# A change to a kernel

A Trainium2 kernel in raw Bass. Each change is traced through the code before it is run; then its result is given, and at the end why.

## The inputs

The reference program's inputs, by name, type and shape:

~~~text
L0_attn_hidden_states: float32 [8, 256, 256]
L0_attn_in_proj_w: float32 [4640, 256]
L0_attn_z_bias: float32 [256]
L0_attn_conv_w: float32 [4352, 4]
L0_attn_conv_b: float32 [4352]
L0_attn_D: float32 [32]
L0_attn_out_proj_w: float32 [256, 256]
L0_attn_norm1_w: float32 [256]
L0_attn_norm2_w: float32 [256]
L0_attn_gate_w: float32 [1024, 256]
L0_attn_up_w: float32 [1024, 256]
L0_attn_down_w: float32 [256, 1024]
L0_ffn_W: float32 [256, 256]
L0_ffn_gate_w: float32 [8, 256]
L0_ffn_A: float32 [8, 16, 256]
L0_ffn_B: float32 [8, 256, 16]
L1_attn_Wq: float32 [256, 256]
L1_attn_bq: float32 [256]
L1_attn_Wk: float32 [256, 256]
L1_attn_bk: float32 [256]
L1_attn_Wv: float32 [256, 256]
L1_attn_bv: float32 [256]
L1_attn_Wo: float32 [256, 256]
L1_attn_bo: float32 [256]
L1_ffn_router_w: float32 [64, 256]
L1_ffn_router_bias: float32 [64]
L1_ffn_gate_w: float32 [64, 64, 256]
L1_ffn_up_w: float32 [64, 64, 256]
L1_ffn_down_w: float32 [64, 256, 64]
L1_ffn_sh_gate_w: float32 [2, 256, 256]
L1_ffn_sh_up_w: float32 [2, 256, 256]
L1_ffn_sh_down_w: float32 [2, 256, 256]
~~~

## The kernel

This version passes the check below. Parts that the changes do not touch are left out, as marked.

~~~python
from contextlib import ExitStack
import concourse.bass as bass
from concourse import mybir
ALU = mybir.AluOpType
ACT = mybir.ActivationFunctionType
AX = mybir.AxisListType
F32 = mybir.dt.float32
BF16 = mybir.dt.bfloat16
U32 = mybir.dt.uint32
P = 128
D = 256
DC = D // P
SEQ = 256
# ... lines 14 to 17 left out
SEQS = GROUP // SEQ
EPS = 1e-5
HEADS = 32
STATE = 64
# ... lines 22 to 29 left out
TRI = 3 * P
# ... lines 31 to 33 left out
AHEADS = 16
DK = D // AHEADS
APAIRS = SEQS * AHEADS // 2
# ... lines 37 to 41 left out
LANES = P // TOPK
EG = P // CAP
EGROUPS = E1 // EG
class BankPlan:
# ... lines 46 to 49 left out
    def use(self, key, bank, r=0):
        if (key, r) in self.place:
            raise ValueError(f"{key} has its bank already")
        self.place[key, r] = (bank, self.count[bank])
        self.bank_of[key] = bank
        self.count[bank] += 1
    def __getitem__(self, key):
        return self.banks[self.bank_of[key]]
    def of(self, key, r):
        return self.banks[self.place[key, r][0]]
    def before(self, key, r):
        b, n = self.place[key, r]
        return self.drained_sems[b], self.base[b] + n + 1
    def full(self, key, r):
        b, n = self.place[key, r]
        return self.full_sems[b], self.base[b] + n + 1
    def drained(self, key, r):
        b, n = self.place[key, r]
        return self.drained_sems[b], self.base[b] + n + 2
    def fills(self, key, r=None):
        return self.full_sems[self.bank_of[key] if r is None else self.place[key, r][0]]
    def drains(self, key, r=None):
        return self.drained_sems[self.bank_of[key] if r is None else self.place[key, r][0]]
class Signal:
    def __init__(self, sem, per):
        self.sem, self.per = sem, per
    def at(self, r, n):
        return r * self.per + n
def sandwich(nc, A, out):
    with ExitStack() as ctx:
# ... lines 80 to 85 left out
        def settle(eng):
            eng.sem_inc(settled, 1)
# ... lines 88 to 92 left out
        full = [sem(f"bank_full{i}") for i in range(8)]
        drained = [sem(f"bank_drained{i}") for i in range(8)]
# ... lines 95 to 135 left out
        x1 = sb("x1", [P, TILES, D])
# ... lines 137 to 139 left out
        mv = sb("mv", [P, TILES, 2])
# ... lines 141 to 158 left out
        prT = [turned_p[:, 2 * i:2 * i + 2, :] for i in range(2)] + [dec[:, 2 * i:2 * i + 2, :] for i in range(3)] \
# ... lines 160 to 191 left out
        table = sb("table", [P, 3, EGROUPS])
# ... lines 193 to 204 left out
        qT = [hf[:, 2:4, :], hf[:, 4:6, :]]
        kT = [sz, yg]
# ... lines 207 to 218 left out
        before = sb("before", [P, TILES + 1, E1], BF16)
# ... lines 220 to 228 left out
        SHARED = [(0, 0), (1, 0), (0, 1), (1, 1)]
# ... lines 230 to 238 left out
        plan = BankPlan(banks, full, drained)
        for j in range(2):
            plan.use(("T", "mix", j), 6 + j, -1)
        for r in range(ROUNDS):
# ... lines 243 to 256 left out
            if r > 0:
                plan.use("R", 6, r - 1)
                plan.use(("SG", SHARED[0]), 7, r - 1)
# ... lines 260 to 264 left out
            for g, (p, b) in enumerate(steps):
# ... lines 266 to 270 left out
            if r > 0:
                plan.use(("SU", SHARED[0]), 1, r - 1)
            for j in range(2):
                plan.use(("T", "ffn", j), 2 + j, r)
            for f in range(FF // P):
                plan.use(("G", f), 4 + f % 2, r)
                plan.use(("U", f), f % 2, r)
            if r > 0:
                for n, gj in enumerate(SHARED[1:]):
                    plan.use(("SG", gj), 6, r - 1)
                    plan.use(("SU", gj), 7, r - 1)
                    if n == 0:
                        plan.use("pos", 6, r - 1)
                plan.use("table", 7, r - 1)
                for j in range(2):
                    plan.use(("SD", j), 6 + j, r - 1)
            for j in range(2):
                plan.use(("F", j), 2 + j, r)
            for j in range(2):
# ... lines 290 to 300 left out
            for c in range(DC):
                plan.use(("Q", c, 0), 6 * c, r)
                plan.use(("K", c, 0), 6 * c + 1, r)
            plan.use(("V", 0), 2, r)
            plan.use(("T", "att", 1), 0, r)
            plan.use(("V", 1), 6, r)
# ... lines 307 to 313 stand in the diff
                plan.use(("K", c, 1), 1 - c, r)
            for f in range(APAIRS // 2):
# ... lines 316 to 331 left out
        for g, j in SHARED:
            plan.use(("SG", (g, j)), g, LAST)
# ... lines 334 to 341 left out
        H = [slice(0, 2), slice(2, 4)]
# ... lines 343 to 358 left out
        u_ready = signal("u_ready", 8)
# ... lines 360 to 423 left out
        ot = [home[:, s, :] for home in (tmp, xin, xf, x1) for s in range(4)]
# ... lines 425 to 464 left out
        def load_experts(sp, p):
            for g in (2 * p, 2 * p + 1):
                sp.dma_start(egu[g], A["w_egu"][:, :, g * EG:(g + 1) * EG, :]).then_inc(e_in[p], 16)
                rows = slice(g % 2 * F1, g % 2 * F1 + F1)
# ... lines 469 to 489 left out
        def tail_tensor(pe):
# ... lines 491 to 500 left out
            def gate_up(p):
# ... lines 502 to 504 left out
                for i in range(2):
                    for e in range(EG):
                        rows = slice(CAP * e, CAP * (e + 1))
# ... lines 508 to 515 left out
            def down(p):
# ... lines 517 to 519 left out
                for e in range(EG):
                    rows = slice(CAP * e, CAP * (e + 1))
# ... lines 522 to 551 left out
            for q, tiles in enumerate(sum_sets):
# ... lines 553 to 555 left out
                for i in tiles:
                    acc = sum_of[i]
                    pe.wait_ge(yk_in[i], 16)
                    for b in range(TOPK):
                        rows = slice(LANES * b, LANES * (b + 1))
# ... lines 561 to 848 left out
        def transposes(pe, stage, n, src, j, r):
# ... lines 850 to 852 left out
            else:
                pe.wait_ge(u_ready.sem, u_ready.at(r, 2 * n - 1 + j))
# ... lines 855 to 859 left out
            mm.then_inc(plan.fills(key, r), 1)
        def transposes_by_chunks(pe, stage, n, src, j, r):
            pe.wait_ge(u_ready.sem, u_ready.at(r, 2 * n - 1 + j))
            for c in range(DC):
# ... lines 864 to 868 left out
                mm.then_inc(plan.fills(key, r), 1)
        def linear(pe, key, w, cols, r):
# ... lines 871 to 874 left out
            mm.then_inc(plan.fills(key), 1)
        def first_linears(pe, stage, parts, r, turned_round):
            for j in range(2):
                pe.wait_ge(*plan.drained(("T", stage, j), turned_round))
                tokens = slice(j * HALF, (j + 1) * HALF)
                for key, w, cols in parts:
# ... lines 881 to 886 left out
                    if j == 1:
                        mm.then_inc(plan.fills(key), 1)
# ... lines 889 to 896 left out
        def pair_banks(key):
            return both_cb[plan.bank_of[key] // 2 - 1]
        def diagonals_apart(x):
            return x.rearrange("p (b n) -> p b n", n=P)[:, 0:3:2, :]
        @block.tensor
        def _(pe):
# ... lines 903 to 916 left out
            def multiply_zeros(key, n, r):
                pe.wait_ge(*plan.before(key, r))
                for i in range(n):
                    mm = pe.matmul(plan.of(key, r)[:, :], zeros_bf[:, :], zeros_wide, start=True, stop=True)
                    if i == n - 2:
                        mm.then_inc(plan.fills(key, r), 1)
                mm.then_inc(plan.drains(key, r), 1)
            def route(j, d):
# ... lines 925 to 927 left out
                for i in range(2):
                    t = 2 * j + i
                    for k in range(DC):
                        mm = pe.matmul(plan.of(key, d)[:, i * E1:(i + 1) * E1], uT_moe[:, k, t * P:(t + 1) * P],
                                       w_rt[:, k, :], start=k == 0, stop=k == DC - 1)
                mm.then_inc(plan.fills(key, d), 1)
            def route_all(d):
# ... lines 935 to 937 left out
                for t in range(TILES):
                    for k in range(DC):
# ... lines 940 to 947 stand in the diff
                        for k in range(DC):
                            mm = pe.matmul(plan.of(key, d)[:, i * HALF:(i + 1) * HALF],
                                           w_sgu[:, k, o + i * P:o + (i + 1) * P],
                                           uT_moe[:, k, j * HALF:(j + 1) * HALF],
                                           start=k == 0, stop=k == DC - 1)
                    mm.then_inc(plan.fills(key, d), 1)
            def shared_down(j, d, tiles=(0, 1)):
                key = ("SD", j)
                if tiles[0] == 0:
                    for g in range(SHF // P // 2):
                        pe.wait_ge(*plan.drained(("SU", (g, j)), d))
                    pe.wait_ge(*plan.before(key, d))
                for i in tiles:
                    t = 2 * j + i
                    for f in range(SHF // P):
                        mm = pe.matmul(plan.of(key, d)[:, i * D:(i + 1) * D], shared[:, f, t * P:(t + 1) * P],
                                       w_sdn[:, f, :], start=f == 0, stop=f == SHF // P - 1)
                if tiles[-1] == 1:
                    mm.then_inc(plan.fills(key, d), 1)
            def positions(d):
# ... lines 968 to 974 left out
                mm.then_inc(plan.fills("pos"), 1)
            def last_positions(j):
# ... lines 977 to 979 left out
                for i in range(2):
                    t = 2 * j + i
                    rows = plan.of(key, LAST)[:, i * E1:(i + 1) * E1]
# ... lines 983 to 986 left out
                mm.then_inc(plan.fills(key, LAST), 1)
            def add_to_table(d):
                pe.wait_ge(*plan.before("table", d))
# ... lines 990 to 995 left out
                mm.then_inc(plan.fills("table"), 1)
            def add_last_rows():
                pe.wait_ge(*plan.before("table", LAST))
# ... lines 999 to 1006 left out
                mm.then_inc(plan.fills("table", LAST), 1)
# ... lines 1008 to 1012 left out
            for r in range(ROUNDS):
# ... lines 1014 to 1025 left out
                mm.then_inc(plan.fills("cumT"), 1)
# ... lines 1027 to 1030 left out
                for c in range(DC):
# ... lines 1032 to 1036 left out
                    mm.then_inc(plan.fills(("XT", c)), 1)
# ... lines 1038 to 1040 left out
                def products(n):
                    p, b, e = uses[n]
                    rows = slice(e * STATE, (e + 1) * STATE)
# ... lines 1044 to 1052 left out
                def add_y(p, b):
                    pe.wait_ge(*plan.drained(("CB", p, b), r))
                    ns = [2 * step_of[i, b] + e for i in (p - 1, p) for e in range(2)]
                    for i in range(2):
                        for n in ns:
# ... lines 1058 to 1065 left out
                            else:
                                pe.matmul(y[:, o + P:o + SEQ], x_block(2 * b + 1, q, hq),
                                          s[:, SEQ:TRI], start=False, stop=True,
                                          skip_group_check=True).then_inc(y_added.sem, 1)
                def states_times_queries(g):
# ... lines 1071 to 1076 left out
                    mm.then_inc(plan.fills(("CB", p, b)), 1)
                for p in range(PAIRS):
# ... lines 1079 to 1110 left out
                    if p == 0:
                        for c in range(DC):
                            pe.wait_ge(*plan.before(("Y", c), r))
                            pe.matmul(plan[("Y", c)][:, :], zeros_bf[:, :], zeros_wide, start=True,
                                      stop=False, skip_group_check=True).then_inc(plan.fills(("Y", c)), 1)
# ... lines 1116 to 1118 left out
                def project_out(c, j):
                    for i in range(2):
                        t = 2 * j + i
                        mm = pe.matmul(plan[("O", j)][:, i * D:(i + 1) * D], yg[:, c, t * P:(t + 1) * P],
                                       w_out[:, c, :], start=c == 0 and i == 0, stop=c == DC - 1,
                                       skip_group_check=True)
                    if c == DC - 1:
                        mm.then_inc(plan.fills(("O", j)), 1)
# ... lines 1127 to 1133 left out
                if r > 0:
                    shared_hidden(*SHARED[0], r - 1)
# ... lines 1136 to 1138 left out
                    transposes(pe, "ffn", 1, u, j, r)
                pe.wait_ge(w_sem["ffn"], 48)
                first_linears(pe, "ffn", [(("G", 0), w_gu, slice(0, P)), (("U", 0), w_gu, slice(FF, FF + P))],
# ... lines 1142 to 1148 stand in the diff
                        linear(pe, ("G", f), w_gu, slice(f * P, (f + 1) * P), r)
                        linear(pe, ("U", f), w_gu, slice(FF + f * P, FF + (f + 1) * P), r)
                for j in range(2):
# ... lines 1152 to 1159 left out
                    mm.then_inc(plan.fills(("F", j)), 1)
                pe.wait_ge(w_sem["lora"], 32)
                for j in range(2):
                    if r > 0:
                        if j == 0:
                            add_to_table(r - 1)
                        else:
                            shared_down(0, r - 1, (0,))
                    elif j == 1:
                        multiply_zeros(("zeros_lora", 0), 12, r)
                    transposes_by_chunks(pe, "lora", 2, u, j, r)
                    for k in range(DC):
                        pe.wait_ge(*plan.drained(("T", "lora", j, k), r))
                        for t in (2 * j, 2 * j + 1):
                            if k == 0:
                                pe.wait_ge(*plan.before(("L", t), r))
                            mm = pe.matmul(plan[("L", t)][:, 0:LW], uT[:, k, t * P:(t + 1) * P],
                                           w_lora[:, k, :], start=k == 0, stop=k == DC - 1)
                            if k == DC - 1:
                                mm.then_inc(plan.fills(("L", t)), 1)
                for j in range(2):
                    pe.wait_ge(hw_ready.sem, hw_ready.at(r, j + 1))
                    for t in (2 * j, 2 * j + 1):
                        pe.wait_ge(*plan.before(("LT", t), r))
                        pe.transpose(plan[("LT", t)][:, 0:P], hw[:, t, :], ident[:, :])\
                            .then_inc(plan.fills(("LT", t)), 1)
                    for t in (2 * j, 2 * j + 1):
                        pe.wait_ge(*plan.drained(("LT", t), r))
                        pe.matmul(plan[("L", t)][:, 0:D], hwT[:, t * P:(t + 1) * P], w_lb[:, :],
                                  start=False, stop=True, skip_group_check=True).then_inc(lora_added.sem, 1)
# ... lines 1190 to 1196 left out
                def queries_or_keys(name, c, j):
                    key, cols = (name, c, j), slice(j * HALF, (j + 1) * HALF)
                    pe.wait_ge(*plan.before(key, r))
                    for k in range(DC):
                        mm = pe.matmul(plan.of(key, r)[:, cols], w_att[:, k, "QK".index(name), c * P:(c + 1) * P],
                                       uT[:, k, cols], start=k == 0, stop=k == DC - 1)
                    mm.then_inc(plan.fills(key), 1)
                transposes_by_chunks(pe, "att", 3, u, 0, r)
                for k in range(DC):
                    pe.wait_ge(*plan.drained(("T", "att", 0, k), r))
                    for c in range(DC):
                        for name in "QK":
# ... lines 1209 to 1214 left out
                            if k == DC - 1:
                                mm.then_inc(plan.fills(key, r), 1)
                def values(j):
# ... lines 1218 to 1223 left out
                    mm.then_inc(plan.fills(("V", j)), 1)
                def scores(n, k):
                    if n is not None:
                        b, c, e, heads = of_pair(n)
                        o = b * SEQ
                        pe.wait_ge(*plan.drained(("Q", c, b), r))
                        pe.wait_ge(*plan.drained(("K", c, b), r))
                        S = pair_banks(("S", n))
                        pe.wait_ge(*plan.before(("S", n), r))
                        for part in range(P // HKEYS):
                            for i, (h, rows) in enumerate(heads):
                                pe.matmul(of_key_part(S[:, i, :], part), mask_rows[rows, part, :],
                                          mask_keys[rows, :].unsqueeze(1).broadcast_to([HKEYS, 2, HKEYS]),
                                          start=part == 0, stop=False, skip_group_check=True)
# ... lines 1238 to 1269 stand in the diff
                    for i in range(2):
                        mm = pe.transpose(plan[("NM", q)][:, i * P:(i + 1) * P], nmax[:, q % 2, i, :], ident[:, :])
                    mm.then_inc(plan.fills(("NM", q)), 1)
                def add_o(four, parts=(0, 1)):
# ... lines 1274 to 1277 left out
                    for i in parts:
                        for k in (2 * four, 2 * four + 1):
                            b, c, e, heads = of_pair(k)
                            for x, (h, rows) in enumerate(heads):
                                o = plan[key][rows, 0:SEQ]
                                probs = prT[k % 6][:, x, :]
                                v = v_pad[:, 2 * b + i, h // 2, h % 2, :]
                                if i == 0:
                                    pe.matmul(o.rearrange("p (a n) -> p a n", n=P), v, diagonals_apart(probs),
                                              start=True, stop=False, skip_group_check=True)
                                else:
                                    mm = pe.matmul(o[:, P:SEQ], v, probs[:, P:SEQ], start=False, stop=True,
                                                   skip_group_check=True)
                    if parts[-1] == 1:
                        mm.then_inc(plan.fills(key), 1)
                def project_o(j, parts=(0, 1)):
# ... lines 1294 to 1303 left out
                                           w_att[:, c, 3, :], start=c == 0 and r < LAST, stop=c == DC - 1)
                    if parts[-1] == 1:
                        mm.then_inc(plan.fills(("W", j)), 1)
# ... lines 1307 to 1325 stand in the diff
                        queries_or_keys(*fillers[n])
                    if n == 17:
                        project_o(0)
# ... lines 1329 to 1334 left out
                if r < LAST:
# ... lines 1336 to 1340 left out
                    continue
                add_o(3, (1,))
                turn_maxima(3)
# ... lines 1344 to 1375 left out
        def _(act):
            act.wait_ge(consts_in, 160)
            def turned(stage, j, r, scale=None):
# ... lines 1379 to 1388 left out
                ins.then_inc(plan.drains(key, r), 1)
            def turned_by_chunks(stage, j, r):
                for c in range(DC):
                    key = ("T", stage, j, c)
                    act.wait_ge(*plan.full(key, r))
                    act.activation(uT[:, c, j * HALF:(j + 1) * HALF], plan.of(key, r)[:, 0:HALF], ACT.Copy)\
                        .then_inc(plan.drains(key, r), 1)
            def softplus(r):
# ... lines 1397 to 1399 left out
                act.activation(sp_b[:, :], sp_a[:, :], ACT.Exp, scale=-1.0).then_inc(exp_dt.sem, 1)
                act.wait_ge(exp_dt.sem, exp_dt.at(r, 1))
                act.activation(sp_a[:, :], sp_b[:, :], ACT.Ln, bias=1.0).then_inc(dt_log.sem, 1)
            def gated(gk, uk, i, r, d):
                seq = ffn_steps(r)
                f = seq[i][2]
                act.wait_ge(*plan.full((gk, f), d))
# ... lines 1407 to 1409 left out
                act.activation(sg[:, i % 2, :], plan.of((gk, f), d)[:, :], ACT.Silu)\
                    .then_inc(plan.drains((gk, f), d), 1)
            def shared_sum(j, d):
                key = ("SD", j)
                act.wait_ge(*plan.full(key, d))
                act.activation(tmp[:, H[j], :], plan.of(key, d)[:, :]
                               .rearrange("p (t d) -> p t d", t=2), ACT.Copy).then_inc(plan.drains(key, d), 1)
            def expert_exp(d):
                act.wait_ge(top_ready.sem, top_ready.at(d, 1))
                act.activation(wk_moe[:, :, :], lk[:, :, :], ACT.Exp).then_inc(top_exp.sem, 1)
# ... lines 1420 to 1425 left out
            for r in range(ROUNDS):
# ... lines 1427 to 1447 left out
                act.activation(cum_tok[:, :, :], plan["cumT"][:, 0:TILES * HEADS]
                               .rearrange("p (t h) -> p t h", t=TILES), ACT.Copy)\
                                   .then_inc(plan.drains("cumT"), 1)
                for c in range(DC):
                    key = ("Z", c)
                    act.wait_ge(*plan.full(key, r))
                    act.activation(sz[:, c, :], plan[key][:, :], ACT.Silu, bias=chan[:, c, 0:1])\
                        .then_inc(plan.drains(key), 1)
# ... lines 1456 to 1458 left out
                for c in range(DC):
# ... lines 1460 to 1465 left out
                    ins.then_inc(plan.drains(("XT", c)), 1)
# ... lines 1467 to 1506 left out
                for i, (gk, uk, f) in enumerate(ffn_steps(r)):
                    gated(gk, uk, i, r, r if gk == "G" else r - 1)
                if r > 0:
                    expert_exp(r - 1)
                else:
                    act.activation(sm[:, 0:1], chan[:, 0, 0:1], ACT.Exp)
                for j in range(2):
                    turned_by_chunks("lora", j, r)
                    if j == 1:
                        act.wait_ge(lora_top.sem, lora_top.at(r, 1))
                        act.activation(wk[:, H[0], 0:2], wk[:, H[0], 0:2], ACT.Exp).then_inc(lora_exp.sem, 1)
# ... lines 1518 to 1520 left out
                            .then_inc(lora_lg.sem, 1)
                for j in range(2):
# ... lines 1523 to 1534 stand in the diff
                    for e in range(2):
                        if name == "Q":
                            ins = act.activation(qT[e][:, c, cols], plan.of(key, r)[:, cols], ACT.Identity,
                                                 bias=qbias[:, c, e:e + 1], scale=parity[:, 6 + e:7 + e])
                        else:
                            ins = act.activation(kT[e][:, c, cols], plan.of(key, r)[:, cols], ACT.Identity,
                                                 bias=kbias[:, c, e:e + 1], scale=parity[:, 4 + e:5 + e])
                    ins.then_inc(plan.drains(key), 1)
                turned_by_chunks("att", 0, r)
                if r > 0:
                    shared_sum(1, r - 1)
                for c in range(DC):
                    for name in "QK":
                        keep_queries_or_keys(name, c, 0)
# ... lines 1549 to 1559 stand in the diff
                        turned("mix", k - 13, r, 2)
                if r < LAST:
                    softplus(r + 1)
                else:
                    act.wait_ge(norm_shift, 1)
                    for t in range(2):
                        ins = act.activation(xf[:, t, :], x1[:, t, :], ACT.Identity, bias=sm[:, t:t + 1],
                                             scale=rs[:, t:t + 1])
                    ins.then_inc(u_ready.sem, 1)
                turned("moe", 0, r)
            def shared_silu(g, j):
                act.wait_ge(*plan.full(("SG", (g, j)), LAST))
                if j == 1:
                    act.wait_ge(*plan.drained(("SU", (g, 0)), LAST))
                act.activation(sg[:, g, :], plan.of(("SG", (g, j)), LAST)[:, :], ACT.Silu)\
                    .then_inc(plan.drains(("SG", (g, j)), LAST), 1)
            def kept_logits(j):
                key = ("R", j)
                act.wait_ge(ids_ready, j + 1)
                act.activation(lgt[:, H[j], :], plan.of(key, LAST)[:, 0:2 * E1].rearrange("p (t e) -> p t e", t=2),
                               ACT.Copy).then_inc(plan.drains(key, LAST), 1)
# ... lines 1581 to 1590 left out
        def _(pool):
# ... lines 1592 to 1600 left out
            pool.memset(table[:, :, :], 0.0).then_inc(pads_zero, 1)
# ... lines 1602 to 1623 left out
            for r in range(ROUNDS):
                for g in range(2 * PAIRS):
                    pool.wait_ge(crow_in[g % CROWS], (r * (2 * PAIRS // CROWS) + g // CROWS) * 16 + 16)
                    settle(pool)
                    for e in range(2):
                        diagonal = crow[g % CROWS][:, e, :].rearrange("p (b l) -> p b l", l=P)[:, 0:3:2, :]
                        if steps[g][1] == 0:
# ... lines 1631 to 1633 left out
                            continue
# ... lines 1635 to 1637 left out
                    if g % 2 == 0 and p in shared_taps:
# ... lines 1639 to 1641 left out
                        settle(pool)
                        x = bc[:, p % 3, 0, :].rearrange("p (b l) -> p b l", b=SEQS)[:, :, TAPS - 1:SEQ]
                        pool.tensor_tensor(x, x, first_product, ALU.add).then_inc(b_conv_sum.sem, 1)
                    if g % 2 == 1 and 2 <= p < PAIRS - 1:
                        pool.wait_ge(tap3.sem, tap3.at(r, p - 1))
                        pool.wait_ge(*plan.drained(("BC", p, 1), r))
                        settle(pool)
                        x = bc[:, p % 3, 1, :].rearrange("p (b l) -> p b l", b=SEQS)[:, :, TAPS - 1:SEQ]
# ... lines 1650 to 1658 stand in the diff
                att = len(POWERS) - 4
                for n in range(att):
                    power(n + 1, POWERS[n], r)
# ... lines 1662 to 1692 left out
        def _(dve):
# ... lines 1694 to 1751 left out
            def tap(r, s, chunks, taps_done):
# ... lines 1753 to 1758 left out
                for n, (key, dst, j) in enumerate(chunks):
# ... lines 1760 to 1767 left out
                    else:
                        ins.then_inc(plan.drains(key), 1)
            def tap_and_drain(r, s, key, dst, j):
# ... lines 1771 to 1773 left out
                dve.scalar_tensor_tensor(d, x, conv_w[:, j, TAPS - 1 - s:TAPS - s], d, ALU.mult, ALU.add)\
                    .then_inc(plan.drains(key), 1)
            last_tap = [0]
            def sum_dt(r):
# ... lines 1778 to 1780 left out
                dve.scalar_tensor_tensor(sp_b[:, :], dt, 0.0, sp_a[:, :], ALU.max, ALU.add)\
                    .then_inc(plan.drains("dt"), 1)
# ... lines 1783 to 1790 left out
            def shared_gate(g, j, sg_at, d):
                dve.wait_ge(*plan.drained(("SG", (g, j)), d))
                key = ("SU", (g, j))
                dve.wait_ge(*plan.full(key, d))
                dve.tensor_tensor(
                    shared[:, 2 * g:2 * g + 2, j * HALF:(j + 1) * HALF],
                    sg[:, sg_at, :].rearrange("p (f n) -> p f n", f=2),
                    plan.of(key, d)[:, :].rearrange("p (f n) -> p f n", f=2), ALU.mult).then_inc(plan.drains(key, d), 1)
# ... lines 1799 to 1903 left out
            def add_rows(d):
                dve.wait_ge(*plan.full("table", d))
                dve.tensor_tensor(table[:, :, :], table[:, :, :],
                                  plan["table"][:, 0:3 * EGROUPS].rearrange("p (h g) -> p h g", h=3),
                                  ALU.add).then_inc(plan.drains("table"), 1)
                dve.wait_ge(*plan.drained("table", d))
# ... lines 1910 to 1919 left out
            for r in range(ROUNDS):
                norms = [0]
                def ask(variance, cols):
                    norms[0] += 1
                    dve.tensor_scalar(ve[:, cols], variance, EPS, None, ALU.add).then_inc(var_ready.sem, 1)
                def answered():
                    dve.wait_ge(rstd_ready.sem, rstd_ready.at(r, norms[0]))
                def inv_std(variance, cols):
                    ask(variance, cols)
                    answered()
# ... lines 1930 to 1938 left out
                def moments(srcs, cols):
                    row_stats(srcs, cols)
                    row_moments(cols)
                def norm(srcs, dst, cols):
                    moments(srcs, cols)
                    inv_std(mv[:, cols, 1], cols)
                    return normed(srcs, dst, cols)
                def normed(srcs, dst, cols):
                    for t, s in zip(range(cols.start, cols.stop), srcs):
                        ins = dve.tensor_scalar(dst[:, t, :], s, mv[:, t, 0:1], rs[:, t:t + 1],
                                                ALU.subtract, ALU.mult)
                    return ins
# ... lines 1951 to 1962 left out
                def take_shift(j, stage):
                    dve.wait_ge(u_ready.sem, u_ready.at(r, 2 * stage + j + 1))
# ... lines 1965 to 1967 left out
                def tiles(x, cols):
                    return [x[:, t, :] for t in range(cols.start, cols.stop)]
# ... lines 1970 to 1976 left out
                def output(c, cols, added):
# ... lines 1978 to 1980 left out
                    if cols.stop == GROUP:
                        ins.then_inc(plan.drains(("Y", c)), 1)
# ... lines 1983 to 2000 left out
                for g in range(2 * PAIRS):
# ... lines 2002 to 2014 left out
                    dve.tensor_tensor(sc[g % 4], dec[:, d:d + 2, :], both_cb[g % 2][:, :, 0:TRI],
                                      ALU.mult).then_inc(plan.drains(("CB", p, b)), 1)
# ... lines 2017 to 2023 left out
                for j in range(2):
                    dve.wait_ge(*plan.full(("O", j), r))
                    dve.tensor_tensor(half_of(h1, j), plan[("O", j)][:, :], half_of(hn, j), ALU.add)\
                        .then_inc(plan.drains(("O", j)), 1)
                for j in range(2):
                    dve.wait_ge(sumsq.sem, sumsq.at(r, 2 * j + 2))
                    inv_std(sm[:, H[j]], H[j])
                    for t in (2 * j, 2 * j + 1):
                        ins = dve.tensor_scalar(u[:, t, :], h1[:, t, :], rs[:, t:t + 1], None, ALU.mult)
                    ins.then_inc(u_ready.sem, 1)
                def gate(f, sg_at):
                    dve.wait_ge(*plan.drained(("G", f), r))
                    dve.wait_ge(*plan.full(("U", f), r))
                    dve.tensor_tensor(hf[:, f, :], sg[:, sg_at, :], plan[("U", f)][:, :], ALU.mult)\
                        .then_inc(plan.drains(("U", f)), 1)
# ... lines 2039 to 2045 stand in the diff
                    if r > 0 and i == 0:
                        routed_experts(ALL, r - 1)
# ... lines 2048 to 2066 left out
                for j in range(2):
                    dve.wait_ge(*plan.full(("F", j), r))
                    dve.tensor_tensor(half_of(h1, j), plan[("F", j)][:, :], half_of(h1, j), ALU.add)\
                        .then_inc(plan.drains(("F", j)), 1)
                    dve.wait_ge(*plan.drained(("F", j), r))
                    moments(tiles(h1, H[j]), H[j])
                    inv_std(mv[:, H[j], 1], H[j])
# ... lines 2074 to 2080 stand in the diff
                    dve.wait_ge(lora_lg.sem, lora_lg.at(r, 2 * j + 2))
                    settle(dve)
                    for t in (2 * j, 2 * j + 1):
                        ins = dve.max(mx[:, t, :], lg0[:, t, :])
                    link(ins)
                    settle(dve)
# ... lines 2087 to 2115 left out
                def low_rank_sum(j):
                    answered()
                    for t in (2 * j, 2 * j + 1):
                        dve.scalar_tensor_tensor(x1[:, t, :], plan[("L", t)][:, 0:D], rs[:, t:t + 1], x1[:, t, :],
                                                 ALU.mult, ALU.add).then_inc(plan.drains(("L", t)), 1)
                    for t in (2 * j, 2 * j + 1):
                        dve.wait_ge(*plan.drained(("L", t), r))
                    add_shift(j)
                    moments(tiles(x1, H[j]), H[j])
                    ask(mv[:, H[j], 1], H[j])
                dve.wait_ge(lora_added.sem, lora_added.at(r, 2))
                moments(low_rank_rows(0), H[0])
                ask(mv[:, H[0], 1], H[0])
                low_rank_sum(0)
                dve.wait_ge(lora_added.sem, lora_added.at(r, 4))
                row_stats(low_rank_rows(1), H[1])
                answered()
                normed(tiles(x1, H[0]), u, H[0]).then_inc(u_ready.sem, 1)
                row_moments(H[1])
                ask(mv[:, H[1], 1], H[1])
# ... lines 2136 to 2138 left out
                answered()
                normed(tiles(x1, H[1]), u, H[1]).then_inc(u_ready.sem, 1)
                by_head = att_rows[:, 0, :].rearrange("p (h d) -> p h d", d=DK)
                def keep_values(j):
# ... lines 2143 to 2147 left out
                    ins.then_inc(plan.drains(("V", j)), 1)
                def attended(j):
                    dve.wait_ge(*plan.full(("W", j), r))
                    dve.tensor_tensor(h1[:, H[j], :],
                                      plan[("W", j)][:, :].rearrange("p (t d) -> p t d", t=2),
                                      att_rows[:, 1, :].unsqueeze(1).broadcast_to([P, 2, D]),
                                      ALU.add).then_inc(plan.drains(("W", j)), 1)
# ... lines 2155 to 2165 left out
                def routed_norm(j):
# ... lines 2167 to 2170 left out
                    normed(tiles(x1, H[j]), xf, H[j]).then_inc(u_ready.sem, 1)
                def maxima(n):
                    b, c, e, heads = of_pair(n)
                    dve.wait_ge(*plan.full(("S", n), r))
                    S = pair_banks(("S", n))
# ... lines 2176 to 2179 left out
                    ins.then_inc(plan.drains(("S", n)), 1)
                def keep_maxima(q):
# ... lines 2182 to 2187 left out
                    ins.then_inc(plan.drains(("NM", q)), 1)
                def output_rows(f):
# ... lines 2190 to 2195 left out
                    dve.transpose(flat, plan[key][:, 0:SEQ]).then_inc(plan.drains(key), 1)
# ... lines 2197 to 2208 left out
                for n in range(APAIRS):
                    if n >= 10 and n % 2 == 0:
                        outputs(n // 2 - 5)
# ... lines 2212 to 2218 stand in the diff
                if r == LAST:
                    break
                outputs(3)
# ... lines 2222 to 2256 left out
            def last_residual(j):
                powers(j + 1)
                add_scaled(j, projected(j), x1).then_inc(plan.drains(("W", j)), 1)
# ... lines 2260 to 2269 left out
            dve.wait_ge(u_ready.sem, u_ready.at(LAST, 7))
            normed(tiles(x1, H[1]), xf, H[1]).then_inc(u_ready.sem, 1)
# ... lines 2272 to 2278 left out
def _layouts(np, i):
# ... lines 2280 to 2289 left out
    heads = [4 * (4 * (p // 8) + 2 * (p % 2) + e) + p % 8 // 2 for p in range(16) for e in range(2)]
# ... lines 2291 to 2295 left out
    rows = np.zeros((128, 3, 4, 4), f)
# ... lines 2297 to 2349 left out
~~~

## The check

Each version is built for the chip and then run in the instruction-level simulator with its race detector on. The run must end, and the outputs must be finite and agree with the reference within bounds. A version can fail by a data race, a semaphore race, a deadlock, NaN or inf, wrong values, a read of memory that it has not written, or a refusal by the build. The simulator fills memory that was never written with NaN and refuses most reads of bytes that still belong to an earlier tile.

## Change 1, to the kernel above

~~~diff
--- before.py
+++ after.py
@@ -307,7 +307,8 @@
             for k in range(APAIRS):
                 plan.use(("S", k), 4 if k in (0, 2) else (6, 2)[k % 2], r)
             for k in range(APAIRS):
-                plan.use(("ST", k), 2 if k > 11 and k % 2 == 0 else 4, r)
+                for x in range(2):
+                    plan.use(("ST", k, x), (2 if k > 11 and k % 2 == 0 else 4) + x, r)
             plan.use(("NM", 0), 1, r)
             for c in range(DC):
                 plan.use(("Q", c, 1), c, r)
@@ -940,8 +941,12 @@
                         mm = pe.matmul(plan.of("R", d)[:, t * E1:(t + 1) * E1], uT_moe[:, k, t * P:(t + 1) * P],
                                        w_rt[:, k, :], start=k == 0, stop=k == DC - 1)
                 mm.then_inc(plan.fills("R", d), 1)
-            def shared_hidden(g, j, d):
+            def shared_up(g, j, d):
+                shared_hidden(g, j, d, ("SU",))
+            def shared_hidden(g, j, d, names=("SG", "SU")):
                 for name, o in (("SG", 2 * g * P), ("SU", SHF + 2 * g * P)):
+                    if name not in names:
+                        continue
                     key = (name, (g, j))
                     pe.wait_ge(*plan.before(key, d))
                     for i in range(2):
@@ -1142,7 +1147,7 @@
                               r, r)
                 for gk, uk, f in ffn_steps(r)[1 if r == 0 else 2:]:
                     if gk == "SG":
-                        shared_hidden(*f, r - 1)
+                        shared_hidden(*f, r - 1, ("SG", "SU") if f != SHARED[3] else ("SG",))
                         if f == SHARED[1]:
                             positions(r - 1)
                     else:
@@ -1168,6 +1173,8 @@
                     elif j == 1:
                         multiply_zeros(("zeros_lora", 0), 12, r)
                     transposes_by_chunks(pe, "lora", 2, u, j, r)
+                    if r > 0 and j == 0:
+                        shared_up(1, 1, r - 1)
                     for k in range(DC):
                         pe.wait_ge(*plan.drained(("T", "lora", j, k), r))
                         for t in (2 * j, 2 * j + 1):
@@ -1238,32 +1245,34 @@
                     if k is not None:
                         bt, ct, et, heads_t = of_pair(k)
                         ot = bt * SEQ
-                        ST = pair_banks(("ST", k))
                         pe.wait_ge(*plan.drained(("NM", k // 4), r))
-                        pe.wait_ge(*plan.before(("ST", k), r))
-                    for half_of_keys in range(2):
-                        if n is not None:
-                            for i, (h, rows) in enumerate(heads):
-                                qh, kh = qT[e][rows, c, o:o + SEQ], kT[e][rows, c, o:o + SEQ]
-                                if half_of_keys == 0:
-                                    pe.matmul(S[:, i, 0:P], qh[:, 0:P], kh[:, 0:P], start=False, stop=False,
-                                              skip_group_check=True)
-                                else:
-                                    mm = pe.matmul(S[:, i, P:TRI], qh[:, P:SEQ], kh[:, 0:SEQ], start=False,
-                                                   stop=True, skip_group_check=True)
-                            if half_of_keys == 1:
-                                mm.then_inc(plan.fills(("S", n)), 1)
-                        if k is not None:
-                            for i, (h, rows) in enumerate(heads_t):
-                                qh, kh = qT[et][rows, ct, ot:ot + SEQ], kT[et][rows, ct, ot:ot + SEQ]
-                                if half_of_keys == 0:
-                                    pe.matmul(diagonals_apart(ST[:, i, :]), kh[:, 0:P], qh[:, 0:SEQ], start=True,
-                                              stop=False, skip_group_check=True)
-                                else:
-                                    mm = pe.matmul(ST[:, i, P:SEQ], kh[:, P:SEQ], qh[:, P:SEQ], start=False,
-                                                   stop=True, skip_group_check=True)
-                            if half_of_keys == 1:
-                                mm.then_inc(plan.fills(("ST", k)), 1)
+                    def part_of_scores(i, part):
+                        h, rows = heads[i]
+                        qh, kh = qT[e][rows, c, o:o + SEQ], kT[e][rows, c, o:o + SEQ]
+                        if part == 0:
+                            return pe.matmul(S[:, i, 0:P], qh[:, 0:P], kh[:, 0:P], start=False, stop=False,
+                                             skip_group_check=True)
+                        return pe.matmul(S[:, i, P:TRI], qh[:, P:SEQ], kh[:, 0:SEQ], start=False, stop=True,
+                                         skip_group_check=True)
+                    def part_of_turned(x, part):
+                        h, rows = heads_t[x]
+                        ST = plan.of(("ST", k, x), r)
+                        qh, kh = qT[et][rows, ct, ot:ot + SEQ], kT[et][rows, ct, ot:ot + SEQ]
+                        if part == 0:
+                            pe.wait_ge(*plan.before(("ST", k, x), r))
+                            pe.matmul(diagonals_apart(ST), kh[:, 0:P], qh[:, 0:SEQ], start=True, stop=False,
+                                      skip_group_check=True)
+                        else:
+                            pe.matmul(ST[:, P:SEQ], kh[:, P:SEQ], qh[:, P:SEQ], start=False, stop=True,
+                                      skip_group_check=True).then_inc(plan.fills(("ST", k, x), r), 1)
+                    for part in range(2):
+                        for i in range(2):
+                            if n is not None:
+                                mm = part_of_scores(i, part)
+                            if k is not None:
+                                part_of_turned(part, i)
+                    if n is not None:
+                        mm.then_inc(plan.fills(("S", n)), 1)
                 def turn_maxima(q):
                     pe.wait_ge(*plan.drained(("S", 4 * q + 3), r))
                     pe.wait_ge(*plan.before(("NM", q), r))
@@ -1307,19 +1316,21 @@
                 values(0)
                 add_at = {9: (0, (0,)), 10: (0, (1,)), 11: (1, (0,)), 12: (1, (1,)), 13: (2, (0,)), 14: (2, (1,)),
                           15: (3, (0,)), 16: (3, (1,)), 17: (4, (0, 1)), 18: (5, (0, 1)), 20: (6, (0, 1))}
-                fillers = {4: ("Q", 0, 1), 5: ("K", 0, 1), 6: ("Q", 1, 1), 7: ("K", 1, 1)}
+                fillers = {3: ("Q", 0, 1), 5: ("K", 0, 1), 6: ("Q", 1, 1), 7: ("K", 1, 1)}
                 for n in range(APAIRS + LAG if r < LAST else APAIRS):
                     if n == 9:
                         for j in range(2):
                             pe.wait_ge(*plan.drained(("V", j), r))
                     if n in add_at:
                         add_o(*add_at[n])
+                    if n == 4:
+                        turn_maxima(0)
                     scores(n if n < APAIRS else None, n - LAG if LAG <= n < APAIRS + LAG else None)
-                    if n >= 4 and n % 4 == 0 and n <= APAIRS:
+                    if n > 4 and n % 4 == 0 and n <= APAIRS:
                         turn_maxima(n // 4 - 1)
                     if n == 0:
                         transposes(pe, "att", 3, u, 1, r)
-                    if n == 1:
+                    if n == 3:
                         pe.wait_ge(*plan.drained(("T", "att", 1), r))
                         values(1)
                     if n in fillers:
@@ -1523,12 +1534,12 @@
                     if j == 1:
                         act.wait_ge(lora_top.sem, lora_top.at(r, 2))
                         act.activation(wk[:, H[1], 0:2], wk[:, H[1], 0:2], ACT.Exp).then_inc(lora_exp.sem, 1)
-                        if r > 0:
-                            shared_sum(0, r - 1)
                     for t in (2 * j, 2 * j + 1):
                         act.wait_ge(*plan.full(("LT", t), r))
                         act.activation(hwT[:, t * P:(t + 1) * P], plan[("LT", t)][:, 0:P],
                                        ACT.Copy).then_inc(plan.drains(("LT", t)), 1)
+                if r > 0:
+                    shared_sum(0, r - 1)
                 def keep_queries_or_keys(name, c, j):
                     key, cols = (name, c, j), slice(j * HALF, (j + 1) * HALF)
                     act.wait_ge(*plan.full(key, r))
@@ -1549,11 +1560,12 @@
                 turned("att", 1, r)
                 keep_queries_or_keys("Q", 0, 1)
                 for k in range(APAIRS):
-                    act.wait_ge(*plan.full(("ST", k), r))
                     if k >= 6:
                         act.wait_ge(*plan.full(("OT", (k - 6) // 2), r))
-                    act.activation(prT[k % 6], pair_banks(("ST", k))[:, :, 0:TRI], ACT.Exp)\
-                        .then_inc(plan.drains(("ST", k)), 1)
+                    for x in range(2):
+                        act.wait_ge(*plan.full(("ST", k, x), r))
+                        act.activation(prT[k % 6][:, x, :], plan.of(("ST", k, x), r)[:, 0:TRI], ACT.Exp)\
+                            .then_inc(plan.drains(("ST", k, x), r), 1)
                     if k < 3:
                         keep_queries_or_keys("KQK"[k], (k + 1) // 2, 1)
                     if k in (13, 14) and r < LAST:
@@ -1650,9 +1662,9 @@
                         pool.tensor_tensor(x, x, last_product, ALU.add).then_inc(conv_sum.sem, 1)
                 def keep_causal(ks):
                     for k in ks:
-                        pool.wait_ge(*plan.drained(("ST", k), r))
-                        settle(pool)
                         for i in range(2):
+                            pool.wait_ge(*plan.drained(("ST", k, i), r))
+                            settle(pool)
                             x = prT[k % 6][:, i, 0:SEQ].rearrange("p (b n) -> p b n", n=P)
                             pool.affine_select(x, x, pattern=[[0, 2], [1, P]], base=0, channel_multiplier=-1,
                                                compare_op=ALU.is_ge, fill=0.0).then_inc(causal.sem, 1)
@@ -2039,7 +2051,9 @@
                 if r > 0:
                     routed_logits_all(r - 1)
                 for i, (gk, uk, f) in enumerate(ffn_steps(r)):
-                    if gk == "SG":
+                    if gk == "SG" and f == SHARED[3]:
+                        late_gate = i % 2
+                    elif gk == "SG":
                         shared_gate(*f, i % 2, r - 1)
                     else:
                         gate(f, i % 2)
@@ -2074,7 +2088,12 @@
                     add_scaled(j, tiles(h1, H[j]), xin).then_inc(x_free.sem, 1)
                     dve.wait_ge(x_free.sem, x_free.at(r, j + 1))
                     keep_shift(j)
-                    norm(tiles(x1, H[j]), u, H[j]).then_inc(u_ready.sem, 1)
+                    moments(tiles(x1, H[j]), H[j])
+                    ask(mv[:, H[j], 1], H[j])
+                    if r > 0 and j == 1:
+                        shared_gate(*SHARED[3], late_gate, r - 1)
+                    answered()
+                    normed(tiles(x1, H[j]), u, H[j]).then_inc(u_ready.sem, 1)
                 if r > 0:
                     add_rows(r - 1)
                 for j in range(2):
@@ -2212,7 +2231,7 @@
                     if n >= 4 and n % 4 == 0:
                         keep_maxima(n // 4 - 1)
                     maxima(n)
-                    if n == 1:
+                    if n == 3:
                         keep_values(1)
                     if n in (5, 6) and r < LAST:
                         ahead_rmsnorm(r + 1, n - 5)
~~~

### Trace

1. Diff, in order.
- Plan: ("ST", k) becomes ("ST", k, x), one key per head, on bank 2+x or 4+x.
- `shared_hidden` gains `names`; `shared_up` issues only "SU".
- PE ffn loop: SHARED[3] = (1,1) issues only its "SG".
- PE lora loop: `shared_up(1, 1, r - 1)` is added after `transposes_by_chunks` for j == 0.
- `scores` is rebuilt from `part_of_scores` and `part_of_turned`.
- PE attention: the Q(0,1) filler moves from n=4 to 3, `turn_maxima(0)` goes before scores at n=4, and `values(1)` moves from n=1 to 3.
- ACT: `shared_sum(0)` comes after both LT copies, and there is one Exp per head.
- Pool: `keep_causal` waits per head.
- DVE: the gate of SHARED[3] moves into the j == 1 norm; `norm` is split; `keep_values(1)` moves to n == 3.

2. ST keys. For k=0 the banks are 4 and 5, for k=11 they are 4 and 5, and for k=12 and 14 they are 2 and 3. S(0) and S(2) occupy the pair 4/5 but count only on bank 4. Could ST(0,1) write bank 5 before S(2) is read out? The PE first waits `before(("ST",0,0))` on bank 4, which is S(2)'s drain, and the drain comes from the DVE instruction(s) covering the pair. The PE's waits stand in its stream ahead of head 1, so bank 5 is covered by the earlier wait. S(15), on pair 2/3, is planned ahead of ST(12). The users of banks 3 and 5 after ST are partly left out.

3. `part_of_turned(x, part)` is called as `part_of_turned(part, i)`. Are the swapped names a fault? The loop gives (0,0), (0,1), (1,0), (1,1) for (part, i). Read as (x, part), that is head 0 start, head 0 finish, head 1 start, head 1 finish. Each head has one start=True matmul, then its second product and one fill. All four cases are covered, and the has_written bits of the two banks are separate, so the order is valid.

4. Consumers of ST. ACT waits `full(("ST", k, x))` and writes `prT[k % 6][:, x, :]`. The OT wait for k>=6 still stands before both writes. Pool waits `drained(("ST", k, i))` before its select of the same half, and `causal` still counts two per k. Each half is ordered behind its writer.

5. Attention order. V(1) is on bank 6, planned before S(4), the first S there (S(0) and S(2) are on 4, odd k on 2). The PE now issues scores(3), then values(1), then turn_maxima(0), then scores(4). DVE runs maxima(3), keep_values(1), keep_maxima(0), maxima(4). turn_maxima(0) needs S(3) drained, which DVE does without needing S(4). scores(4) needs V(1) drained, which also comes first. On bank 1, NM(0) at n=4 comes before K(0,1) at n=5 and Q(1,1) at n=6, as planned. Q(0,1) at n=3 on bank 0 follows T att 1, issued at n=0. ACT keeps that Q before its k loop. No circle appears here.

6. Bank 7 around the moved "SU". The plan for r > 0 is unchanged:
`plan.use(("SG", gj), 6, r - 1)`, `plan.use(("SU", gj), 7, r - 1)` for SHARED[1:], then `plan.use("table", 7, r - 1)`.
Let SU(1,0) have place m on bank 7. Then SU(0,1) has m+1, SU(1,1) has m+2, and table has m+3. Nothing is left out between the last SU and table.
`before(table)` is drained[7] >= base+(m+3)+1 = base+m+4. `drained(SU(1,1))` is base+(m+2)+2 = base+m+4. They are the same value, so table cannot start until SU(1,1) is drained.

7. PE order in the lora loop at r=1, j=0: `add_to_table(r - 1)`, whose first line is `pe.wait_ge(*plan.before("table", d))`; then `transposes_by_chunks(pe, "lora", 2, u, 0, r)`; then the new `shared_up(1, 1, r - 1)`. In the ffn loop SHARED[3] now issues only ("SG",). Thus the matmuls and the `plan.fills` of SU(1,1) stand behind the wait for its own drain on the same PE queue.

8. Can another increment bring drained[7] to base+m+4? Only the drain of SU(1,1) is due next; it is made by `shared_gate(*SHARED[3], late_gate, r - 1)` on DVE, which waits `plan.full(("SU", (1,1)), 0)`. That fill needs the PE. The later uses, table and ("SD", 1) among them, also need PE fills behind the stuck wait. `multiply_zeros(("zeros_lora", 0), ...)` does raise a drain itself, but it runs only at r == 0 with j == 1. The drains already made leave the count at base+m+3, one short.

9. The rest of round 1. DVE finishes norm j=0 and raises `u_ready`, then at j=1 asks for the variance and stops at full SU(1,1). ACT reaches `turned_by_chunks("lora", 0, 1)` and waits for chunk fills that the PE never issues. PE waits on DVE, and DVE waits on PE. No schedule changes this, since both orders are program order.

10. Smaller places. `late_gate` keeps `i % 2` for the same sg slot, and the ("SG",(1,1)) Silu still fills it; ffn steps after it could matter to that slot, but the listing of `ffn_steps` is left out. `shared_sum(0)` writes tmp later on ACT; it needs SD(0), which the PE issues in parts elsewhere, and that lies past the stop.

11. Weighing. The attention rewrite of round 0 shows no fault in its printed lines. In the first round with r > 0, the PE blocks at `before("table")` on bank 7, waiting for a tile that it issues only afterwards. That is certain on every schedule, and it is met before the moved attention work of that round. The forecast is a hang.

Verdict before the run: it deadlocks (chance of passing: 3 in 100).

### Result

The version deadlocked.

~~~text
DeadlockException: Deadlock detected!
simulate(): machine quiescent with 25 timeline(s) still parked — deadlock:
  core 0 I-10077: parked on SemWait { wait: SyncWait { sync_type: semaphore, id: 132, ant_name: Some("var_ready"), wait_mode: sem_ge_imm, wait_value: Some(21), wait_reg: None }, receive_overhead_ns: 35 }
  core 0 I-12488: parked on SemWait { wait: SyncWait { sync_type: semaphore, id: 109, ant_name: Some("bank_full7"), wait_mode: sem_ge_imm, wait_value: Some(17), wait_reg: None }, receive_overhead_ns: 7 }
  core 0 I-2918: parked on SemWait { wait: SyncWait { sync_type: semaphore, id: 117, ant_name: Some("bank_drained7"), wait_mode: sem_ge_imm, wait_value: Some(18), wait_reg: None }, receive_overhead_ns: 12 }
  core 0 I-324: parked on SemWait { wait: SyncWait { sync_type: semaphore, id: 116, ant_name: Some("bank_drained6"), wait_mode: sem_ge_imm, wait_value: Some(25), wait_reg: None }, receive_overhead_ns: 0 }
[cut]
~~~

## Trying a fix

Steps 6 to 8 found it. `bank_drained7` at 18 is the PE's wait before "table", and `bank_full7` at 17 is DVE's wait for SU(1,1). The repair must issue SU(1,1) first. The `j == 1` branch keeps both the planned order and the moved product.

~~~diff
--- before.py
+++ after.py
@@ -1167,7 +1167,6 @@
                 for j in range(2):
                     if r > 0:
-                        if j == 0:
+                        if j == 1:
                             add_to_table(r - 1)
-                        else:
                             shared_down(0, r - 1, (0,))
                     elif j == 1:
~~~

SU(1,1) now needs only the drain of SU(0,1). DVE can gate it in the `j == 1` norm, which frees bank 7 for "table"; `add_rows` comes later on DVE. No count changes. The table product now reads its inputs later, after L(0) and L(1), and the left-out lines may let another engine reuse them. The moved attention work of the later rounds was hidden by the stop, so a second fault remains possible. Chance of passing: 82 in 100.

The patched version passed the check.

The pass confirms that issuing `add_to_table` after `shared_up` ends the deadlock, and it showed no second fault; the patched version was not run on a chip. It cures the fault and keeps the moved product and gate. It gives up issuing the table product before the first lora transposes. "The repair must issue SU(1,1) first" is too strong: planning "table" ahead of SU(1,1), with `add_rows` ahead of the gate, would also break the circle.

## Why change 1 failed

The rule comes from the code of `BankPlan`: `before` of a use and `drained` of the use planned just ahead of it on the same bank are the same count. So a queue that fills a bank has to issue its uses in planned order. Before the change, the ffn loop issued SU(1,1) on the tensor queue ahead of `add_to_table`, and `shared_gate` stood ahead of `add_rows` on the DVE, so both queues followed the plan. A chip would hang too: the Trainium skill's page on debugging hangs names unsatisfiable semaphore waits as a cause.

The trace in hindsight. The forecast was right. Step 6 decided it with steps 7 and 8: table needs base+m+4, which is also the drain value of SU(1,1), and base+m+3 had been reached. The message's numbers agree with base+m = 14. The stop in round 1 settled nothing about the later attention work; the patched version then passed with that work unchanged. Step 10 left the `late_gate` slot open because `ffn_steps` is not printed; the patched version keeps that slot and the place of the gate, and it passes the simulator. Step 2 left other users of banks 3 and 5 unseen, and step 9's place for ACT is not named by the message.

To carry over. When work is moved later on one queue while its place in a per-bank use plan stays, check that every use planned after it on that bank is also issued after it, for both the filling and the draining engine.
